# A change to a kernel

A Trainium2 kernel in raw Bass. Each change is traced through the code before it is run; then its result is given, and at the end why.

## The inputs

From the reference program:

~~~python
kernel_name = 'mk_flamingo_gated_d1_seqx_r4_3d1105'
~~~

The reference program's inputs, by name, type and shape:

~~~text
x: float32 [2, 512, 1024]
ctx_4096: float32 [2, 1024, 1024]
g_xattn: float32 [1]
g_ffn: float32 [1]
L0_xattn_x1_scale: float32 [1]
L0_xattn_x1_zp: float32 [1]
L0_xattn_x2_scale: float32 [1]
L0_xattn_x2_zp: float32 [1]
L0_ffn_W_gate: float32 [1024, 8]
L0_ffn_b_gate: float32 [8]
L0_ffn_W_e: float32 [8, 1024, 1024]
L0_ffn_b_e: float32 [8, 1024]
~~~

## The kernel

This version passes the check below. Parts that the changes do not touch are left out, as marked.

~~~python
import concourse.bass as bass
from concourse import mybir
from contextlib import ExitStack
def flamingo_gated_moe(nc, x, ctx_kv, small, W_gate, W_e, b_e, out):
    f32, f32r, bf16, f16 = mybir.dt.float32, mybir.dt.float32r, mybir.dt.bfloat16, mybir.dt.float16
    i32, u32, u8 = mybir.dt.int32, mybir.dt.uint32, mybir.dt.uint8
    ALU, ACT = mybir.AluOpType, mybir.ActivationFunctionType
    AX = mybir.AxisListType
    P = 128
    B, S, D = x.shape
    E = W_e.shape[0]
    KT = D // P
    NT = B * S // P
# ... lines 14 to 20 stand in the diff
    EPS = 1e-5
    WSZ = KT * D
    NCH = 4
    CK = KT // NCH
    CW = WSZ // NCH
    x_t = x.rearrange("b (n p) d -> (b n) p d", p=P)
    out_rows = out.rearrange("b s d -> (b s) d")
    out_t = out.rearrange("b (n p) d -> (b n) p d", p=P)
    ctx_t = ctx_kv.rearrange("b (k p) d -> (b k) p d", p=P)
    w_t = W_e.rearrange("e p k h -> p e k h")
    y_dram = nc.dram_tensor("y_scratch", (NT * P, D), f32, kind="Internal").ap()
    y_t = y_dram.rearrange("(n p) d -> n p d", p=P)
    NQ = 4
    QD = D // NQ
    QP = P // NQ
    y_quarters = y_dram.rearrange("t (q d) -> (t q) d", q=NQ)
    ctx = ExitStack()
    with ctx:
        def sb(name, shape, dt):
            return ctx.enter_context(nc.sbuf_tensor(name, shape, dt))
        def sem(name):
            return ctx.enter_context(nc.semaphore(name))
        KB = 1024
        arena = sb("arena", [P, 200 * KB], u8)
        base = nc.sbuf_base - 200 * KB
        def at(name, shape, dt, off):
            return nc.alloc_sbuf_tensor_at(name, shape, dt, offset=base + off)
        WHI, WLO, STG, YT, GB, RES, BIA = 0, 64 * KB, 128 * KB, 160 * KB, 176 * KB, 184 * KB, 192 * KB
        w_hi = at("w_hi", [P, 2 * WSZ], f32r, WHI)
        w_lo = at("w_lo", [P, 2 * WSZ], f32r, WLO)
        stage = at("stage", [P, KT, D], f32, STG)
        yT_hi = [at(f"yT_hi{q}", [P, KT, P], f32r, YT + 4 * KB * q) for q in range(2)]
        yT_lo = [at(f"yT_lo{q}", [P, KT, P], f32r, YT + 8 * KB + 4 * KB * q) for q in range(2)]
        y_rows = [at(f"y_rows{q}", [P, D], f32, GB + 4 * KB * q) for q in range(2)]
        res = [at(f"res{q}", [P, D], f32, RES + 4 * KB * q) for q in range(2)]
        bias = at("bias", [P, 2 * D], f32, BIA)
        xt = at("xt", [P, NT, D], f32, WHI + 32 * KB)
        q1T = at("q1T", [P, NT, KT, P], bf16, WLO + 16 * KB)
# ... lines 59 to 65 stand in the diff
        u8c = at("u8c", [P, 4, D], u8, RES)
        ident_b = sb("ident_b", [P, P], bf16)
        ident_f = sb("ident_f", [P, P], f32)
        ones_b = at("ones_b", [P, P], bf16, YT + 8 * KB)
        before = at("before", [P, P], bf16, YT + 8 * KB + 256)
        iota_f = at("iota_f", [P, 32], f32, YT + 8 * KB + 512)
        wg = at("wg", [P, KT, E], f32, YT + 10 * KB)
        tri = at("tri", [P, E + 1, E], f32, YT + 10 * KB + 256)
        iota_pe = at("iota_pe", [P, P, E], bf16, WLO + 32 * KB)
# ... lines 75 to 80 stand in the diff
        par = sb("par", [P, 6 + E], f32)
        bg = par[:, 6:6 + E]
        drv = sb("drv", [P, 16], f32)
        INV1, INV2, D1, D2, C1, C1D1, C1D2, C1KDD, C2, TX, TF, R1, R2, V1, V2, V3 = range(16)
# ... lines 85 to 87 left out
        def dv(c):
            return drv[:, c:c + 1]
# ... lines 90 to 93 left out
        lnv = sb("lnv", [P, 2, 6, NT], f32)
        STD, RST, T1, T2, AA, BB = range(6)
        rsum = sb("rsum", [P, NT], f32)
        lg = sb("lg", [P, TPB, E], f32)
        rank = sb("rank", [P, TPB, E], f32)
        sel = sb("sel", [P, NT + 1, E], bf16)
# ... lines 100 to 104 left out
        pL = sb("pL", [P, NT, E], bf16)
# ... lines 106 to 109 left out
        sv = at("sv", [P, 6, NS], f32, RES + 5 * KB)
        tokens = sb("tokens", [P, E * SPE], f32)
        tok_abs = sb("tok_abs", [P, E * SPE], f16)
# ... lines 113 to 122 stand in the diff
        ps = [ctx.enter_context(nc.psum_tensor(f"ps{i}", [P, HB * 512], f32)) for i in range(2)]
        ps_q = ctx.enter_context(nc.psum_tensor("ps_q", [P, KT, P], bf16))
        ps_y = ctx.enter_context(nc.psum_tensor("ps_y", [P, KT, P], f32))
        ps_s = ctx.enter_context(nc.psum_tensor("ps_s", [P, 512], f32))
        ps_c = ps_s[:, NT + NT * E:]
        ps_g = ps_q[:, :, :].rearrange("p k c -> p (k c)").bitcast(f32)
        ps_o = ps_s[:, :].bitcast(bf16).rearrange("p (k c) -> p k c", c=P)
# ... lines 130 to 138 stand in the diff
        s_ctx = [sem(f"ctx_landed{i}") for i in range(CB)]
        s_w = [sem(f"w_landed{c}") for c in range(NCH)]
        s_bias = [sem(f"bias_landed{q}") for q in range(2)]
# ... lines 142 to 147 left out
        s_v = sem("dve_step")
# ... lines 149 to 164 left out
        s_att = sem("attn_in_psum")
        s_xn = sem("x_new_ready")
        s_rp = sem("rowsums_in_psum")
# ... lines 168 to 175 stand in the diff
        s_lg = sem("logits_read")
        s_sel = sem("selection_ready")
        s_cnt = sem("counts_in_psum")
        s_pos = sem("positions_read")
# ... lines 180 to 185 stand in the diff
        s_idx = sem("indices_ready")
        s_qidx = sem("quarter_indices_ready")
        s_col = sem("columns_ready")
        s_tab = sem("schedule_ready")
        s_hi = sem("w_hi_done")
        s_lo = sem("w_lo_done")
        s_gi = sem("slot_indices_ready")
        s_pp = sem("params_step")
        s_perm = sem("first_rows_in_order")
        s_g = [sem(f"gathered{q}") for q in range(2)]
        s_tp = sem("slot_yT_in_psum")
        s_eh = sem("slot_yT_hi_ready")
        s_el = sem("slot_yT_lo_ready")
        s_mm = sem("slot_matmuls_done")
        s_free = sem("slot_psum_free")
        s_post = sem("slot_result_ready")
        s_sc = sem("slot_scattered")
# ... lines 203 to 223 left out
        def wait_quantised_x(eng, i):
            if i in ACT_X:
                eng.wait_ge(s_xq, ACT_X.index(i) + 1)
            else:
                eng.wait_ge(s_xqd, DVE_X.index(i) + 1)
        def wait_q1(eng, i):
            if i in POOL_Q1:
                eng.wait_ge(s_q1p, POOL_Q1.index(i) + 1)
            else:
                eng.wait_ge(s_q1, DVE_Q1.index(i) + 1)
        def wait_y(eng, i):
            eng.wait_ge(s_y, i + 1)
# ... lines 236 to 243 stand in the diff
            return n_used
        def entry(eng, field, slot, hi, lo=0):
            return eng.value_load(tab[0:1, bass.ds(slot + field, 1)], min_val=lo, max_val=hi)
        def settle(eng):
            eng.sem_inc(s_settled, 1)
        @block.sync
        def _(sp):
# ... lines 251 to 256 left out
            def load_w0(c):
                wait_quantised_ctx(sp, KT + 2 * c + 1)
                sp.dma_start(stage[:, CK * c:CK * (c + 1), :], w_t[:, 0, CK * c:CK * (c + 1), :]).then_inc(s_w[c], 16)
            def load_w1(c):
                sp.wait_ge(s_lo, c + 1)
                sp.dma_start(stage[:, CK * c:CK * (c + 1), :], w_t[:, 1, CK * c:CK * (c + 1), :]).then_inc(s_w[c], 16)
            def load_bias(e):
# ... lines 264 to 272 stand in the diff
            for k in (0, 1):
                load_ctx(k)
            load_x(2)
# ... lines 276 to 287 left out
            for i in range(2):
                store_y(i)
                load_w1(i)
            for i in range(2, TPB):
# ... lines 292 to 306 stand in the diff
                    settle(sp)
                    sp.wait_ge(s_lo, n * NCH - NCH + c + 1)
                    sp.dma_start(stage[:, CK * c:CK * (c + 1), :],
                                 w_t[:, bass.ds(n, 1), CK * c:CK * (c + 1), :].rearrange("p e k h -> p (e k) h")
                                 ).then_inc(s_w[c], 16)
                sp.wait_ge(s_post, entry(sp, BAS - 1, n, MAX_SLOTS, lo=1))
                settle(sp)
                for q in range(2):
                    with sp.If((n & 1) == q):
                        sp.dma_start(bias[:, q * D:(q + 1) * D],
# ... lines 317 to 322 stand in the diff
            pool.memset(ident_f[:, :], 0.0)
            pool.memset(ones_b[:, :], 1.0)
            pool.memset(before[:, :], 1.0)
# ... lines 326 to 355 left out
            def link(ins):
                n_steps[0] += 1
                ins.then_inc(s_pp, 1)
                pool.wait_ge(s_pp, n_steps[0])
# ... lines 360 to 398 left out
            pool.wait_ge(s_att, TPB)
            pool.iota(iota_pe[:, :, :], [[1, P], [0, E]], base=0, channel_multiplier=0,
# ... lines 401 to 448 stand in the diff
            def quantise_ctx(k):
                act.wait_ge(s_ctx[k % CB], 16 * (k // CB + 1))
                if k >= 4:
                    wait_centred_ctx(act, k - 4)
                act.activation(u8c[:, k % 4, :], stage[:, k % CB, :], ACT.Identity, scale=dv(INV2),
                               bias=par[:, 3:4]).then_inc(s_uc, 1)
            def std(which, i, n, count):
                act.wait_ge(s_var[which], count)
                act.activation(lnv[:, which, STD, i:i + n], mv[:, which, i:i + n, 1], ACT.Sqrt,
                               bias=eps[:, :]).then_inc(s_std[which], 1)
            def keep_q1T(i):
                act.wait_ge(s_qt, i + 1)
                act.activation(q1T[:, i, :, :], (ps_o if i in (1, 3, 5) else ps_q)[:, :, :], ACT.Copy).then_inc(s_qe, 1)
            def keep_colsum_hi(b):
                act.wait_ge(s_cp, b + 1)
# ... lines 464 to 473 stand in the diff
                if i in YT_AFTER_GATE:
                    act.wait_ge(s_gate, YT_AFTER_GATE[i] + 1)
                act.activation(yT[YT_HOME[i]][:, :, :], ps_y[:, :, :], ACT.Copy).then_inc(s_ye, 1)
            def split_hi0(c):
# ... lines 478 to 483 stand in the diff
                    wait_q1(act, i - 2)
                act.activation(u8x[:, i % 2, :], xt[:, i, :], ACT.Identity, scale=lnv[:, 0, AA, i:i + 1],
                               bias=lnv[:, 0, BB, i:i + 1]).then_inc(s_xq, 1)
# ... lines 487 to 547 left out
            keep_yT(5)
            std(1, 7, 1, 6)
# ... lines 550 to 593 stand in the diff
        def _(dve):
            n_steps = [0]
            def link(ins):
                n_steps[0] += 1
                ins.then_inc(s_v, 1)
                dve.wait_ge(s_v, n_steps[0])
            dve.sem_inc(s_free, 2)
# ... lines 601 to 660 left out
            def read_rowsums(b):
                dve.wait_ge(s_rp, b + 1)
                dve.tensor_scalar(rsum[:, b * TPB:(b + 1) * TPB], rows_in[b],
                                  dv(C1D2), dv(C1KDD), ALU.mult, ALU.add).then_inc(s_rs, 1)
# ... lines 665 to 683 left out
            def sign(g):
                a, e = GROUPS[g]
                n = e - a
                r = slice(a, e)
                u = lambda t: t[:, 0:n, :]
                link(dve.tensor_scalar(u(flip), sel[:, r, :], -2.0, 1.0, ALU.mult, ALU.add))
                dve.tensor_tensor(sgn[:, r, :], u(flip), tok1[:, r].unsqueeze(2).to_broadcast([P, n, E]), ALU.mult)
                link(dve.scalar_tensor_tensor(u(nback), u(rank), float(TOPK),
                                              back[:, r].unsqueeze(2).to_broadcast([P, n, E]), ALU.is_ge, ALU.mult))
            def positions(g):
                a, e = GROUPS[g]
# ... lines 695 to 700 stand in the diff
                link(dve.tensor_scalar(pH[:, r, :], u(pos), 1.0 / P, -0.498, ALU.mult, ALU.add))
                link(dve.scalar_tensor_tensor(pL[:, r, :], pH[:, r, :], -float(P), u(pos), ALU.mult, ALU.add))
            def slot_matrix(g):
                a, e = GROUPS[g]
                r = slice(a * E, e * E)
                per_slot = lambda t: t[:, a:e, :].rearrange("p i e -> p (i e)").unsqueeze(2).to_broadcast([P, (e - a) * E, SPE])
                link(dve.tensor_tensor(cmp[:, r, :], per_slot(pH),
                                       iota_f[:, 0:SPE].unsqueeze(1).to_broadcast([P, (e - a) * E, SPE]), ALU.is_equal))
                dve.tensor_tensor(R[:, r, :], cmp[:, r, :], per_slot(sgn), ALU.mult).then_inc(s_R, 1)
            def make_onehot(i):
                dve.tensor_tensor(onehot[i][:, :, :], pL[:, i, :].unsqueeze(1).to_broadcast([P, P, E]),
                                  iota_pe[:, :, :], ALU.is_equal).then_inc(s_oh, 1)
# ... lines 713 to 720 stand in the diff
                dve.tensor_tensor(w_lo[:, dst], stage[:, CK * c:CK * (c + 1), :].rearrange("p k h -> p (k h)"),
                                  w_hi[:, dst].bitcast(f32), ALU.subtract).then_inc(s_lo, 1)
# ... lines 723 to 768 left out
            select(0)
            scales(1, 6, 1, 5)
# ... lines 771 to 809 stand in the diff
            ends = base_[:, 1:E].unsqueeze(1).to_broadcast([P, NS, E - 1])
            starts = base_[:, 0:E - 1].unsqueeze(1).to_broadcast([P, NS, E - 1])
            per_expert = lambda a: a.unsqueeze(1).to_broadcast([P, NS, E - 1])
            link(dve.tensor_tensor(sc[:, 0], slot_no, ends, ALU.is_ge))
# ... lines 814 to 868 stand in the diff
            pe.wait_ge(s_const, 1)
            def keep_clock(n, into):
                for _ in range(n):
                    pe.matmul(into, ident_b[:, :], fill[:, :], start=True, stop=True)
# ... lines 873 to 906 left out
            def transpose_y(i):
                wait_y(pe, i)
                if i == 0:
                    pe.wait_ge(s_rs, 1)
# ... lines 911 to 919 stand in the diff
                        last = pe.matmul(rows_in[b][:, i % TPB:i % TPB + 1], q1T[:, i, k, :], ones_b[:, 0:1],
                                         start=(k == 0), stop=(k == KT - 1))
                last.then_inc(s_rp, 1)
            def gate(i):
                if i == 0:
                    pe.wait_ge(s_wg, 16)
# ... lines 926 to 935 stand in the diff
                                     start=(k == 0), stop=(k == KT - 1))
                last.then_inc(s_gate, 1)
            def counts(g):
                first, end = GROUPS[g]
                if end == NT:
                    end = NT + 1
                pe.wait_ge(s_sel, g + 1)
                if g:
                    pe.wait_ge(s_pos, g)
                cols = lambda a: ps_c[:, a * E:end * E].rearrange("p (i e) -> p i e", e=E)
                pe.matmul(cols(first), before[:, :], sel[:, first:end, :], start=True, stop=False)
                for j in range(min(end - 1, NT)):
# ... lines 948 to 954 stand in the diff
                    pe.wait_ge(s_oh, i + 1)
                    for e in range(E):
                        last = pe.matmul(ps_i[:, e * SPE:(e + 1) * SPE], onehot[i][:, :, e], R[:, i * E + e, :],
                                         start=False, stop=(i == NT - 1 and e == E - 1))
                if end == NT:
                    last.then_inc(s_idx_ps, 1)
# ... lines 961 to 1032 left out
            counts(0)
            fold(7)
            transpose_y(5)
# ... lines 1036 to 1072 stand in the diff
                    if k % CK == 0:
                        pe.wait_ge(s_lo, expert * NCH + (k // CK + 1))
                    for lhs, w in ((yT_hi, w_hi), (yT_hi, w_lo), (yT_lo, w_hi)):
                        for h in range(HB):
                            last = pe.matmul(ps[q][:, h * 512:(h + 1) * 512], lhs[q][:, k, :],
# ... lines 1078 to 1109 left out
~~~

## The check

Each version is built for the chip and then run in the instruction-level simulator with its race detector on. The run must end, and the outputs must be finite and agree with the reference within bounds. A version can fail by a data race, a semaphore race, a deadlock, NaN or inf, wrong values, a read of memory that it has not written, or a refusal by the build. The simulator fills memory that was never written with NaN and refuses most reads of bytes that still belong to an earlier tile.

## Change 1, to the kernel above

~~~diff
--- before.py
+++ after.py
@@ -14,7 +14,7 @@
     TPB = S // P
     HB = D // 512
     TOPK = 2
-    MAX_SLOTS = (TOPK * NT * P - E) // P + E
+    MAX_SLOTS = (TOPK * NT * P - E) // P + E + 1
     SPE = B * S // P
     NS = MAX_SLOTS + 4
     QMID = 128.0
@@ -59,7 +59,11 @@
         q2 = at("q2", [P, B * KT, D], bf16, WLO + 32 * KB)
         q1 = at("q1", [P, 4, D], bf16, BIA)
         yT = [at(f"yT{q}", [P, KT, P], f32, (YT, YT + 4 * KB, WLO + 40 * KB, WLO + 44 * KB)[q]) for q in range(4)]
-        y = [at(f"y{q}", [P, D], f32, GB + 4 * KB * q) for q in range(2)]
+        NY = 3
+        y = [at(f"y{q}", [P, D], f32, (GB, GB + 4 * KB, RES + 4 * KB)[q]) for q in range(NY)]
+        yE_hi = at("yE_hi", [P, KT, P], f32r, WLO + 56 * KB)
+        yE_lo = at("yE_lo", [P, KT, P], f32r, WLO + 60 * KB)
+        in_order = [at("in_order0", [P, D], f32, WLO + 60 * KB), res[0]]
         CB = KT
         cs = at("cs", [P, B, D], bf16, YT + 12 * KB)
         u8x = at("u8x", [P, 2, D], u8, WLO + 14 * KB)
@@ -75,6 +79,7 @@
         pw = at("pw", [P, 4, TPB, E, E], bf16, WLO + 34 * KB)
         cmp = at("cmp", [P, NT * E, SPE], f16, WLO + 36 * KB)
         R = at("R", [P, NT * E, SPE], f16, WLO + 37 * KB)
+        oh_first = [at(f"oh_first{b}", [P, TPB, P], bf16, WLO + 38 * KB + KB * b) for b in range(B)]
         onehot = [at(f"onehot{i}", [P, P, E], bf16, WLO + 40 * KB + 2 * KB * i) for i in range(NT)]
         tok1 = sb("tok1", [P, NT], f32)
         back = sb("back", [P, NT], f32)
@@ -113,10 +118,13 @@
         spread = at("spread", [P, NQ, P], f16, YT + 8 * KB + 768)
         quarter = sb("quarter", [P, 1], f32)
         svi = sb("svi", [P, NS], u8)
-        tab = sb("tab", [P, 4 * NS + E + 1], i32)
-        EXPERT, WOFF, NXT, COL, BAS = 0, NS, 2 * NS, 3 * NS, 4 * NS
-        idx = sb("idx", [P, E * SPE], u32)
-        weight = sb("weight", [P, E * SPE], f32)
+        tab = sb("tab", [P, 2 * NS + E + 1], i32)
+        PACK, COL, BAS = 0, NS, 2 * NS
+        PACK_MAX = E * SPE * E * E - 1
+        idx = sb("idx", [P, (E + 1) * SPE], u32)
+        weight = sb("weight", [P, (E + 1) * SPE], f32)
+        early = sb("early", [P, 12], f32)
+        FULL, NFULL, THR, A0, W0, A1, V1F, W1, N1 = range(9)
         qidx = sb("qidx", [P, (E + 1) * SPE, NQ], u32)
         gidx = sb("gidx", [P, 2, NQ], u32)
         sidx = sb("sidx", [P, 2], u32)
@@ -130,9 +138,12 @@
         ps_k = ps_y[:, :, :].rearrange("p k c -> p (k c)")
         ps_i = ps[1][:, 0:E * SPE]
         ps_r = ps[1][:, 512:512 + NQ * E * SPE]
+        first_in = ps_r[:, 0:1]
+        full_in = ps_s[:, 49:50]
+        second_in = ps_s[:, 50:52]
         rows_in = (ps_k[:, 0:TPB], ps_s[:, 0:TPB])
-        gates_in = (ps_s[:, NT:NT + TPB * E], ps_g[:, 0:TPB * E], ps[0][:, 0:E])
-        GROUPS = ((0, TPB), (TPB, NT - 1), (NT - 1, NT))
+        gates_in = (ps_s[:, NT:NT + TPB * E], ps_g[:, 0:TPB * E])
+        GROUPS = ((0, TPB), (TPB, NT))
         s_par = sem("small_inputs_landed")
         s_wg = sem("gate_landed")
         s_x = [sem(f"x_landed{i}") for i in range(NT)]
@@ -168,8 +179,9 @@
         s_rs = sem("rowsums_ready")
         s_y = sem("y_ready")
         s_oa = sem("x_new_with_rowsum")
+        s_oap = sem("x_new_with_rowsum_by_pool")
         s_oi = sem("x_new_stored")
-        s_ys = [sem(f"y_stored{q}") for q in range(2)]
+        s_ys = [sem(f"y_stored{q}") for q in range(NY)]
         s_yt = sem("yT_in_psum")
         s_ye = sem("yT_ready")
         s_gate = sem("gating_in_psum")
@@ -180,6 +192,10 @@
         s_iota = sem("positions_pattern_ready")
         s_oh = sem("onehots_ready")
         s_R = sem("slot_matrix_ready")
+        s_ohf = sem("first_onehots_ready")
+        s_fp = sem("first_rows_placed")
+        s_fx = sem("first_row_numbers_ready")
+        s_first = sem("first_rows_gathered")
         s_idx_ps = sem("indices_in_psum")
         s_abs = sem("token_numbers_ready")
         s_spread = sem("token_numbers_spread")
@@ -236,8 +252,8 @@
         def slab(i):
             return i % 2 if i < TPB else (i + 1) % 2
         def slots(eng, body):
-            n_used = eng.value_load(tab[0:1, BAS + E:BAS + E + 1], min_val=E, max_val=MAX_SLOTS)
-            with eng.Fori(0, (MAX_SLOTS + 1) // 2) as turn:
+            n_used = eng.value_load(tab[0:1, BAS + E:BAS + E + 1], min_val=E + 1, max_val=MAX_SLOTS)
+            with eng.Fori(1, (MAX_SLOTS + 1) // 2) as turn:
                 for q in range(2):
                     with eng.If(turn * 2 + q < n_used):
                         body(turn * 2 + q, q, turn)
@@ -264,9 +280,12 @@
                 sp.dma_start(bias[:, e * D:(e + 1) * D], b_e[e].partition_broadcast(P)).then_inc(s_bias[e], 16)
             def store_y(i):
                 wait_y(sp, i)
-                sp.dma_start(y_t[i], y[i % 2][:, :]).then_inc(s_ys[i % 2], 16)
+                sp.dma_start(y_t[i], y[i % NY][:, :]).then_inc(s_ys[i % NY], 16)
             def store_x_new(i):
-                sp.wait_ge(s_oa, i + 1)
+                if i < TPB:
+                    sp.wait_ge(s_oap, i + 1)
+                else:
+                    sp.wait_ge(s_oa, i - TPB + 1)
                 sp.dma_start(out_t[i], xt[:, i, :]).then_inc(s_oi, 16)
             for i in (0, 1):
                 load_x(i)
@@ -292,15 +311,18 @@
                 store_y(i)
             for i in range(TPB):
                 store_x_new(i)
+            store_y(4)
             sp.wait_ge(s_qt, NT)
             for e in range(2):
                 load_bias(e)
+            store_y(5)
+            load_w1(2)
+            store_y(6)
+            store_y(7)
+            load_w1(3)
             for i in range(TPB, NT):
-                store_y(i)
-            for i in range(TPB, NT - 2):
                 store_x_new(i)
-            load_w1(2)
-            load_w1(3)
+            sp.wait_ge(s_tab, 1)
             with sp.Fori(2, E) as n:
                 for c in range(NCH):
                     sp.wait_ge(s_hi, n * NCH - NCH + c + 1)
@@ -317,6 +339,12 @@
                                      b_e[bass.ds(n, 1), :].rearrange("a d -> (a d)").partition_broadcast(P)
                                      ).then_inc(s_bias[q], 16)
                 sp.nop()
+            n_used = sp.value_load(tab[0:1, BAS + E:BAS + E + 1], min_val=E + 1, max_val=MAX_SLOTS)
+            sp.wait_ge(s_sc, n_used * 16)
+            settle(sp)
+            sp.wait_ge(s_g[0], ((n_used + 2) >> 1) * (16 * NQ))
+            sp.wait_ge(s_g[1], ((n_used + 1) >> 1) * (16 * NQ) + 16)
+            settle(sp)
         @block.gpsimd
         def _(pool):
             pool.memset(ident_b[:, :], 0.0)
@@ -401,48 +429,63 @@
                       allow_small_or_imprecise_dtypes=True).then_inc(s_iota, 1)
             centre_q1(6)
             def add_rowsum(i):
-                pool.wait_ge(s_rs, i // TPB + 1)
+                pool.wait_ge(s_rs, 1)
                 wait_y(pool, i)
-                pool.tensor_scalar(xt[:, i, :], xt[:, i, :], rsum[:, i:i + 1], 1.0, ALU.add, ALU.mult).then_inc(s_oa, 1)
-            for i in range(NT):
-                add_rowsum(i)
-            for i in (NT - 2, NT - 1):
-                pool.wait_ge(s_oa, i + 1)
-                pool.dma_start(out_t[i], xt[:, i, :]).then_inc(s_sc, 16)
+                pool.tensor_scalar(xt[:, i, :], xt[:, i, :], rsum[:, i:i + 1], 1.0, ALU.add, ALU.mult).then_inc(s_oap, 1)
+            def split_lo0(c):
+                pool.wait_ge(s_hi, c + 1)
+                pool.wait_ge(s_rs, c - 1)
+                pool.wait_ge(s_att, TPB * (c - 1))
+                pool.wait_ge(s_lo, c)
+                dst = slice(c * CW, (c + 1) * CW)
+                pool.tensor_tensor(w_lo[:, dst], stage[:, CK * c:CK * (c + 1), :].rearrange("p k h -> p (k h)"),
+                                   w_hi[:, dst].bitcast(f32), ALU.subtract).then_inc(s_lo, 1)
             def gather(q):
                 for b in range(NQ):
                     pool.indirect_dma_start(out=y_rows[q][:, b * QD:(b + 1) * QD], out_offset=None, in_=y_quarters[:, :],
                                             in_offset=bass.IndirectOffsetOnAxis(ap=gidx[:, q, b:b + 1], axis=0)
                                             ).then_inc(s_g[q], 16)
-            for q in range(2):
-                pool.wait_ge(s_ys[q], 16 * NT // 2)
-            pool.wait_ge(s_idx, 1)
-            pool.indirect_dma_start(out=y_rows[0][:, :], out_offset=None, in_=y_dram[:, :],
-                                    in_offset=bass.IndirectOffsetOnAxis(ap=idx[:, 0:1], axis=0)).then_inc(s_g[0], 16)
+            for i in range(TPB):
+                add_rowsum(i)
+            split_lo0(2)
+            for i in range(TPB - 1, TPB - 1 - NY, -1):
+                pool.wait_ge(s_ys[i % NY], 16 * (i // NY + 1))
+            pool.wait_ge(s_fx, 1)
+            pool.indirect_dma_start(out=res[0][:, :], out_offset=None, in_=y_dram[:, :],
+                                    in_offset=bass.IndirectOffsetOnAxis(ap=sidx[:, 0:1], axis=0)).then_inc(s_first, 16)
+            split_lo0(3)
+            for i in range(NT - 1, NT - 1 - NY, -1):
+                pool.wait_ge(s_ys[i % NY], 16 * (i // NY + 1))
+            pool.wait_ge(s_fx, 2)
+            pool.indirect_dma_start(out=y_rows[1][:, :], out_offset=None, in_=y_dram[:, :],
+                                    in_offset=bass.IndirectOffsetOnAxis(ap=sidx[:, 1:2], axis=0)).then_inc(s_g[1], 16)
             pool.wait_ge(s_gi, 1)
+            gather(0)
+            pool.wait_ge(s_oi, 16 * NT)
+            def scatter(q):
+                pool.indirect_dma_start(out=out_rows[:, :],
+                                        out_offset=bass.IndirectOffsetOnAxis(ap=sidx[:, q:q + 1], axis=0),
+                                        in_=res[q][:, :], in_offset=None, compute_op=ALU.add).then_inc(s_sc, 16)
+            pool.wait_ge(s_gi, 2)
             gather(1)
-            pool.wait_ge(s_gi, 2)
-            pool.wait_ge(s_perm, 2)
+            pool.wait_ge(s_post, 1)
+            scatter(0)
+            pool.wait_ge(s_gi, 3)
             gather(0)
-            pool.wait_ge(s_oi, 16 * (NT - 2))
-            pool.wait_ge(s_sc, 32)
+            pool.wait_ge(s_sc, 16)
+            pool.wait_ge(s_post, 2)
+            scatter(1)
             def step(slot, q, turn):
-                pool.wait_ge(s_gi, slot * 2 + 3)
+                pool.wait_ge(s_gi, slot + 2)
                 settle(pool)
                 gather(1 - q)
-                pool.wait_ge(s_gi, slot * 2 + 4)
-                pool.wait_ge(s_sc, slot * 16 + 32)
+                pool.wait_ge(s_sc, slot * 16)
                 settle(pool)
                 pool.wait_ge(s_post, slot + 1)
                 settle(pool)
-                pool.indirect_dma_start(out=out_rows[:, :],
-                                        out_offset=bass.IndirectOffsetOnAxis(ap=sidx[:, q:q + 1], axis=0),
-                                        in_=res[q][:, :], in_offset=None, compute_op=ALU.add).then_inc(s_sc, 16)
+                scatter(q)
             pool.wait_ge(s_tab, 1)
-            n = slots(pool, step)
-            pool.wait_ge(s_sc, n * 16 + 32)
-            pool.wait_ge(s_g[0], ((n + 2) >> 1) * (16 * NQ) + 16)
-            pool.wait_ge(s_g[1], ((n + 3) >> 1) * (16 * NQ))
+            slots(pool, step)
         @block.scalar
         def _(act):
             act.dma_start(par[:, :], small.partition_broadcast(P)).then_inc(s_par, 16)
@@ -464,10 +507,10 @@
                 act.activation(cs[:, b, :], (ps_k if b == 0 else ps[0])[:, :], ACT.Copy).then_inc(s_csh, 1)
             def normalise(i):
                 act.wait_ge(s_ab[1], SCALE2[i])
-                if i >= 2:
-                    act.wait_ge(s_ys[i % 2], 16 * (i // 2))
-                    act.wait_ge(s_yt, i - 1)
-                act.activation(y[i % 2][:, :], xt[:, i, :], ACT.Identity, scale=lnv[:, 1, AA, i:i + 1],
+                if i >= NY:
+                    act.wait_ge(s_ys[i % NY], 16 * (i // NY))
+                    act.wait_ge(s_yt, i - NY + 1)
+                act.activation(y[i % NY][:, :], xt[:, i, :], ACT.Identity, scale=lnv[:, 1, AA, i:i + 1],
                                bias=lnv[:, 1, BB, i:i + 1]).then_inc(s_y, 1)
             def keep_yT(i):
                 act.wait_ge(s_yt, i + 1)
@@ -478,6 +521,9 @@
                 act.wait_ge(s_w[c], 16)
                 act.activation(w_hi[:, c * CW:(c + 1) * CW], stage[:, CK * c:CK * (c + 1), :].rearrange("p k h -> p (k h)"),
                                ACT.Copy).then_inc(s_hi, 1)
+            def add_rowsum(i):
+                act.wait_ge(s_rs, 2)
+                act.activation(xt[:, i, :], xt[:, i, :], ACT.Identity, bias=rsum[:, i:i + 1]).then_inc(s_oa, 1)
             def quantise_x(i):
                 act.wait_ge(s_ab[0], i // 2 + 1)
                 if i >= 2:
@@ -550,44 +596,51 @@
             keep_yT(6)
             normalise(7)
             keep_yT(7)
-            def evacuate_hi(slot, q):
-                act.activation(yT_hi[q][:, :, :], ps_y[:, :, :], ACT.Copy).then_inc(s_eh, 1)
-            def pick_rows(slot, q):
-                col = entry(act, COL, slot, (E + 1) * SPE - 1)
+            def evacuate_hi(slot, into):
+                act.wait_ge(s_tp, slot + 1)
+                act.activation(into[:, :, :], ps_y[:, :, :], ACT.Copy).then_inc(s_eh, 1)
+            def pick_rows(q, col):
                 act.activation(gidx[:, q, :], qidx[:, bass.ds(col, 1), :].rearrange("p c b -> p (c b)"),
                                ACT.Copy).then_inc(s_gi, 1)
+            def split_hi(c, half, chunk):
+                act.wait_ge(s_w[c], chunk)
+                act.activation(w_hi[:, bass.ds(half * WSZ + c * CW, CW)],
+                               stage[:, CK * c:CK * (c + 1), :].rearrange("p k h -> p (k h)"),
+                               ACT.Copy).then_inc(s_hi, 1)
+            def put_in_order(slot, rows):
+                for h in range(HB):
+                    act.activation(in_order[slot][:, h * 512:(h + 1) * 512].rearrange("p (k q c) -> p k q c", q=NQ, c=QP),
+                                   rows[:, :].rearrange("p (q k c) -> p k q c", q=NQ, c=QP)[:, h * KT // 2:(h + 1) * KT // 2],
+                                   ACT.Copy).then_inc(s_perm, 1)
+            for i in range(TPB, NT - 1):
+                add_rowsum(i)
+            act.wait_ge(s_first, 16)
+            put_in_order(0, res[0])
+            add_rowsum(NT - 1)
+            evacuate_hi(0, yE_hi)
+            act.wait_ge(s_g[1], 16)
+            put_in_order(1, y_rows[1])
+            evacuate_hi(1, yT_hi[1])
+            act.wait_ge(s_col, 1)
+            cols = [act.value_load(tab[0:1, COL + i:COL + i + 1], min_val=0, max_val=(E + 1) * SPE - 1) for i in (2, 3)]
             act.wait_ge(s_qidx, 1)
-            act.wait_ge(s_col, 1)
-            pick_rows(1, 1)
-            pick_rows(2, 0)
-            act.wait_ge(s_g[0], 16)
-            for h in range(HB):
-                act.activation(res[0][:, h * 512:(h + 1) * 512].rearrange("p (k q c) -> p k q c", q=NQ, c=QP),
-                               y_rows[0][:, :].rearrange("p (q k c) -> p k q c", q=NQ, c=QP)[:, h * KT // 2:(h + 1) * KT // 2],
-                               ACT.Copy).then_inc(s_perm, 1)
-            act.wait_ge(s_tp, 1)
-            evacuate_hi(0, 0)
+            pick_rows(0, cols[0])
+            pick_rows(1, cols[1])
+            act.wait_ge(s_oi, 16 * NT)
+            for c in range(NCH):
+                split_hi(c, 1, 32)
+            evacuate_hi(2, yT_hi[0])
             act.wait_ge(s_tab, 1)
-            act.wait_ge(s_oi, 16 * (NT - 2))
-            act.wait_ge(s_sc, 32)
+            pick_rows(0, act.value_load(tab[0:1, COL + 4:COL + 5], min_val=0, max_val=(E + 1) * SPE - 1))
             def step(slot, q, turn):
-                act.wait_ge(s_mm, slot + 1)
-                nxt = entry(act, NXT, slot, E - 1)
-                def split_hi(c):
-                    act.wait_ge(s_w[c], nxt * 16 + 16)
-                    act.activation(w_hi[:, bass.ds((nxt & 1) * WSZ + c * CW, CW)],
-                                   stage[:, CK * c:CK * (c + 1), :].rearrange("p k h -> p (k h)"),
-                                   ACT.Copy).then_inc(s_hi, 1)
-                act.wait_ge(s_tp, slot + 2)
-                evacuate_hi(slot + 1, 1 - q)
-                pick_rows(slot + 3, 1 - q)
-                act.wait_ge(s_sc, slot * 16 + 16)
+                act.wait_ge(s_mm, slot)
                 settle(act)
-                col = entry(act, COL, slot, E * SPE - 1)
-                act.activation(sidx[:, q:q + 1], idx[:, bass.ds(col, 1)], ACT.Copy).then_inc(s_gi, 1)
+                nxt = (entry(act, PACK, slot, PACK_MAX) >> 3) & (E - 1)
+                evacuate_hi(slot + 1, yT_hi[1 - q])
+                pick_rows(1 - q, entry(act, COL, slot + 3, (E + 1) * SPE - 1))
                 with act.If(nxt > 0):
                     for c in range(NCH):
-                        split_hi(c)
+                        split_hi(c, nxt & 1, nxt * 16 + 16)
                 act.nop()
             slots(act, step)
         @block.vector
@@ -695,6 +748,8 @@
                 r = slice(a, e)
                 u = lambda t: t[:, 0:e - a, :]
                 dve.wait_ge(s_cnt, g + 1)
+                if g == 0:
+                    dve.tensor_scalar(fl(FULL), full_in, float(P), None, ALU.is_ge)
                 dve.tensor_tensor(u(pos), u(nback), ps_c[:, a * E:e * E].rearrange("p (i e) -> p i e", e=E),
                                   ALU.add).then_inc(s_pos, 1)
                 dve.wait_ge(s_pos, g + 1)
@@ -713,8 +768,32 @@
             def x_stats(i):
                 dve.wait_ge(s_x[i], 16)
                 stats(0, i, i // 2 + 1 if i % 2 else 0)
-            def evacuate_lo(q):
-                dve.tensor_tensor(yT_lo[q][:, :, :], ps_y[:, :, :], yT_hi[q][:, :, :].bitcast(f32),
+            def first_onehot(b):
+                r = slice(b * TPB, (b + 1) * TPB)
+                dve.tensor_tensor(oh_first[b][:, :, :], pL[:, r, 0:1].to_broadcast([P, TPB, P]),
+                                  iota_pe[:, :, 0].unsqueeze(1).to_broadcast([P, TPB, P]), ALU.is_equal).then_inc(s_ohf, 1)
+            def fl(c):
+                return early[:, c:c + 1]
+            def rows_of(q, tokens_in, magnitude):
+                link(dve.scalar_tensor_tensor(fl(magnitude), tokens_in, -1.0, tokens_in, ALU.mult, ALU.max))
+                dve.tensor_scalar(sidx[:, q:q + 1], fl(magnitude), 1.0, -1.0, ALU.max, ALU.add).then_inc(s_fx, 1)
+            def first_rows():
+                dve.wait_ge(s_fp, 1)
+                link(dve.tensor_copy(fl(V1F), first_in))
+                rows_of(0, fl(V1F), A0)
+                dve.tensor_scalar(fl(W0), fl(V1F), 0.0, dv(C2), ALU.is_lt, ALU.mult)
+                dve.tensor_scalar(fl(NFULL), fl(FULL), -1.0, 1.0, ALU.mult, ALU.add)
+                link(dve.tensor_scalar(fl(THR), fl(FULL), float(S), -float(S), ALU.mult, ALU.add))
+            def second_rows():
+                dve.wait_ge(s_fp, 2)
+                link(dve.tensor_scalar(fl(N1), second_in[:, 1:2], fl(FULL), None, ALU.mult))
+                link(dve.scalar_tensor_tensor(fl(V1F), second_in[:, 0:1], fl(NFULL), fl(N1), ALU.mult, ALU.add))
+                rows_of(1, fl(V1F), A1)
+                dve.tensor_scalar(fl(W1), fl(V1F), fl(THR), dv(C2), ALU.is_lt, ALU.mult)
+            def evacuate_lo(slot, into):
+                dve.wait_ge(s_eh, slot + 1)
+                hi = yE_hi if into is yE_lo else yT_hi[yT_lo.index(into)]
+                dve.tensor_tensor(into[:, :, :], ps_y[:, :, :], hi[:, :, :].bitcast(f32),
                                   ALU.subtract).then_inc(s_el, 1)
             def split_lo(c, chunk_no, dst):
                 dve.wait_ge(s_hi, chunk_no)
@@ -771,39 +850,32 @@
             sign(0)
             positions(0)
             dve.wait_ge(s_iota, 1)
-            make_onehot(0)
             x_new(7)
             stats(1, 7, 6)
-            make_onehot(1)
+            first_onehot(0)
             slot_matrix(0)
             scales(1, 7, 1, 6)
-            make_onehot(2)
-            make_onehot(3)
+            first_rows()
+            for i in range(TPB):
+                make_onehot(i)
+            read_rowsums(1)
             select(1)
             sign(1)
             positions(1)
+            first_onehot(1)
+            slot_matrix(1)
             make_onehot(4)
-            read_rowsums(1)
+            second_rows()
             make_onehot(5)
-            slot_matrix(1)
-            select(2)
             make_onehot(6)
-            sign(2)
-            positions(2)
-            slot_matrix(2)
             make_onehot(7)
-            dve.wait_ge(s_idx_ps, 1)
-            link(dve.tensor_copy(tokens[:, :], ps_i))
-            dve.scalar_tensor_tensor(tok_abs[:, :], tokens[:, :], -1.0, tokens[:, :], ALU.mult, ALU.max).then_inc(s_abs, 1)
+            evacuate_lo(0, yE_lo)
             count, base_, rest = cnt[:, 0, :], cnt[:, 1, :], cnt[:, 2, :]
-            dve.wait_ge(s_abs, 1)
-            dve.tensor_scalar(idx[:, :], tok_abs[:, :], 1.0, -1.0, ALU.max, ALU.add).then_inc(s_idx, 1)
             link(dve.tensor_scalar(cnt8[:, :], ps_c[:, NT * E:(NT + 1) * E], 1.0 / P, 0.494, ALU.mult, ALU.add))
             link(dve.tensor_scalar(count[:, 0:E], cnt8[:, :], 1.0, None, ALU.max))
-            dve.wait_ge(s_spread, 1)
-            dve.tensor_scalar(qidx[:, 0:E * SPE, :].rearrange("p c b -> p b c"), ps_r.rearrange("p (b c) -> p b c", b=NQ),
-                              float(NQ), quarter[:, :], ALU.mult, ALU.add).then_inc(s_qidx, 1)
-            dve.tensor_scalar(rest[:, 0:E], count[:, 0:E], -1.0, float(SPE), ALU.mult, ALU.add)
+            link(dve.tensor_scalar(count[:, 0:1], count[:, 0:1], fl(NFULL), 2.0, ALU.add, ALU.max))
+            link(dve.tensor_scalar(rest[:, 0:E], count[:, 0:E], -1.0, float(SPE), ALU.mult, ALU.add))
+            dve.tensor_tensor(rest[:, 0:1], rest[:, 0:1], fl(NFULL), ALU.add)
             link(dve.tensor_tensor(tri9[:, :, :], tri[:, :, :], count[:, 0:E].unsqueeze(1).to_broadcast([P, E + 1, E]), ALU.mult))
             link(dve.tensor_reduce(base_[:, 0:E + 1], tri9[:, :, :], axis=AX.X, op=ALU.add))
             slot_no = iota_f[:, 0:NS].unsqueeze(2).to_broadcast([P, NS, E - 1])
@@ -814,55 +886,74 @@
             dve.tensor_reduce(sv[:, 0, :], sc[:, 0], axis=AX.X, op=ALU.add)
             link(dve.tensor_tensor(sc[:, 1], sc[:, 0], per_expert(rest[:, 0:E - 1]), ALU.mult))
             link(dve.tensor_reduce(sv[:, 1, :], sc[:, 1], axis=AX.X, op=ALU.add))
-            dve.tensor_tensor(tab[:, COL:COL + NS], sv[:, 1, :], iota_f[:, 0:NS], ALU.add).then_inc(s_col, 1)
+            link(dve.scalar_tensor_tensor(sv[:, 2, :], sv[:, 1, :], fl(NFULL), iota_f[:, 0:NS], ALU.subtract, ALU.add))
+            dve.tensor_copy(tab[:, COL:COL + NS], sv[:, 2, :]).then_inc(s_col, 1)
+            dve.wait_ge(s_idx_ps, 1)
+            link(dve.tensor_copy(tokens[:, :], ps_i))
+            dve.scalar_tensor_tensor(tok_abs[:, :], tokens[:, :], -1.0, tokens[:, :], ALU.mult, ALU.max).then_inc(s_abs, 1)
             link(dve.tensor_tensor(sc[:, 0], slot_no, starts, ALU.is_equal))
             link(dve.tensor_tensor(sc[:, 1], sc[:, 0], per_expert(iota_f[:, 1:E]), ALU.mult))
             link(dve.tensor_reduce(sv[:, 4, :], sc[:, 1], axis=AX.X, op=ALU.add))
-            dve.tensor_copy(tab[:, NXT:NXT + NS], sv[:, 4, :])
-            dve.tensor_scalar(weight[:, :], tokens[:, :], 0.0, dv(C2), ALU.is_lt, ALU.mult)
-            link(dve.tensor_scalar(svi[:, :], sv[:, 0, :], 0.5, -0.25, ALU.mult, ALU.add))
-            link(dve.tensor_copy(sv[:, 2, :], svi[:, :]))
-            link(dve.scalar_tensor_tensor(sv[:, 3, :], sv[:, 2, :], -2.0, sv[:, 0, :], ALU.mult, ALU.add))
-            dve.tensor_copy(tab[:, EXPERT:EXPERT + NS], sv[:, 0, :])
-            dve.tensor_scalar(tab[:, WOFF:WOFF + NS], sv[:, 3, :], float(WSZ), None, ALU.mult)
+            dve.wait_ge(s_spread, 1)
+            dve.tensor_scalar(qidx[:, 0:E * SPE, :].rearrange("p c b -> p b c"), ps_r.rearrange("p (b c) -> p b c", b=NQ),
+                              float(NQ), quarter[:, :], ALU.mult, ALU.add).then_inc(s_qidx, 1)
+            link(dve.scalar_tensor_tensor(sv[:, 3, :], sv[:, 4, :], float(E), sv[:, 0, :], ALU.mult, ALU.add))
+            dve.scalar_tensor_tensor(tab[:, PACK:PACK + NS], sv[:, 2, :], float(E * E), sv[:, 3, :], ALU.mult, ALU.add)
             dve.tensor_copy(tab[:, BAS:BAS + E + 1], base_[:, 0:E + 1]).then_inc(s_tab, 1)
+            dve.wait_ge(s_abs, 1)
+            dve.tensor_scalar(idx[:, 0:E * SPE], tok_abs[:, :], 1.0, -1.0, ALU.max, ALU.add).then_inc(s_idx, 1)
+            dve.tensor_scalar(weight[:, 0:E * SPE], tokens[:, :], 0.0, dv(C2), ALU.is_lt, ALU.mult)
             dve.wait_ge(s_idx, 1)
             dve.wait_ge(s_tab, 1)
             def turn_rows(q, quartered):
-                dve.wait_ge(s_g[q], quartered * (16 * NQ) + (16 if q == 0 else 0))
+                dve.wait_ge(s_g[q], quartered * (16 * NQ) + 16 * q)
                 settle(dve)
                 dve.transpose(ps_y[:, :, :].rearrange("p k (b r) -> p k b r", b=NQ),
                               y_rows[q][:, :].rearrange("p (b k r) -> p k b r", b=NQ, k=KT)).then_inc(s_tp, 1)
-            dve.wait_ge(s_eh, 1)
-            evacuate_lo(0)
-            for c in range(NCH // 2, NCH):
-                split_lo(c, c + 1, slice(c * CW, (c + 1) * CW))
-            dve.wait_ge(s_el, 1)
+            def add_bias(q, half):
+                dve.tensor_tensor(res[q][:, :], ps[q][:, :], bias[:, bass.ds(half * D, D)], ALU.add).then_inc(s_free, 1)
+            def weigh(q, by):
+                dve.tensor_scalar(res[q][:, :], res[q][:, :], 0.0, by, ALU.max, ALU.mult).then_inc(s_post, 1)
+            def split_lo1(c):
+                split_lo(c, NCH + c + 1, slice(WSZ + c * CW, WSZ + (c + 1) * CW))
+            evacuate_lo(1, yT_lo[1])
+            split_lo1(0)
+            dve.wait_ge(s_bias[0], 16)
+            dve.wait_ge(s_mm, 1)
+            add_bias(0, 0)
+            dve.wait_ge(s_free, 3)
+            weigh(0, fl(W0))
+            split_lo1(1)
+            turn_rows(0, 1)
+            evacuate_lo(2, yT_lo[0])
+            split_lo1(2)
+            dve.wait_ge(s_el, 3)
             turn_rows(1, 1)
-            dve.wait_ge(s_oi, 16 * (NT - 2))
-            dve.wait_ge(s_sc, 32)
+            split_lo1(3)
+            dve.wait_ge(s_mm, 2)
+            add_bias(1, 0)
+            dve.wait_ge(s_free, 4)
+            weigh(1, fl(W1))
             def step(slot, q, turn):
-                nxt = entry(dve, NXT, slot, E - 1)
-                dve.wait_ge(s_eh, slot + 2)
-                evacuate_lo(1 - q)
+                pack = entry(dve, PACK, slot, PACK_MAX)
+                expert, nxt, col = pack & (E - 1), (pack >> 3) & (E - 1), pack >> 6
+                evacuate_lo(slot + 1, yT_lo[1 - q])
                 dve.wait_ge(s_el, slot + 2)
-                turn_rows(q, turn + 1 + q)
+                turn_rows(q, turn + 1)
                 with dve.If(nxt > 0):
                     for c in range(NCH):
                         split_lo(c, nxt * NCH + c + 1, bass.ds((nxt & 1) * WSZ + c * CW, CW))
-                woff = entry(dve, WOFF, slot, WSZ)
-                expert = entry(dve, EXPERT, slot, E - 1)
                 for b in range(2):
-                    with dve.If(woff == b * WSZ):
+                    with dve.If((expert & 1) == b):
                         dve.wait_ge(s_bias[b], ((expert + 2) >> 1) * 16)
                         settle(dve)
-                col = entry(dve, COL, slot, E * SPE - 1)
-                dve.wait_ge(s_mm, slot + 2)
-                dve.wait_ge(s_sc, slot * 16 + 16)
-                dve.tensor_tensor(res[q][:, :], ps[q][:, :], bias[:, bass.ds(woff >> 3, D)], ALU.add).then_inc(s_free, 1)
+                dve.wait_ge(s_sc, slot * 16 - 16)
+                settle(dve)
+                dve.tensor_copy(sidx[:, q:q + 1], idx[:, bass.ds(col, 1)])
+                dve.wait_ge(s_mm, slot + 1)
+                add_bias(q, expert & 1)
                 dve.wait_ge(s_free, slot + 3)
-                dve.tensor_scalar(res[q][:, :], res[q][:, :], 0.0, weight[:, bass.ds(col, 1)],
-                                  ALU.max, ALU.mult).then_inc(s_post, 1)
+                weigh(q, weight[:, bass.ds(col, 1)])
             slots(dve, step)
         @block.tensor
         def _(pe):
@@ -911,9 +1002,11 @@
                 if i >= 1:
                     pe.wait_ge(s_ye, i)
                 for k in range(KT):
-                    last = pe.transpose(ps_y[:, k, :], y[i % 2][:, k * P:(k + 1) * P], ident_f[:, :])
+                    last = pe.transpose(ps_y[:, k, :], y[i % NY][:, k * P:(k + 1) * P], ident_f[:, :])
                 last.then_inc(s_yt, 1)
             def rowsums(b):
+                if b:
+                    pe.wait_ge(s_pos, 1)
                 for i in range(b * TPB, (b + 1) * TPB):
                     pe.wait_ge(s_qe, i + 1)
                     for k in range(KT):
@@ -926,10 +1019,8 @@
                     pe.wait_ge(s_qe, 6)
                 if i == TPB:
                     pe.wait_ge(s_qe, NT)
-                if i == NT - 1:
-                    pe.wait_ge(s_xn, NT)
                 pe.wait_ge(s_ye, i + 1)
-                g = i // TPB + i // (NT - 1)
+                g = i // TPB
                 into = gates_in[g][:, (i - GROUPS[g][0]) * E:(i - GROUPS[g][0] + 1) * E]
                 for k in range(KT):
                     last = pe.matmul(into, yT[YT_HOME[i]][:, k, :], wg[:, k, :],
@@ -948,7 +1039,40 @@
                     a = max(first, j + 1)
                     last = pe.matmul(cols(a), ones_b[:, :], sel[:, j:j + 1, :].to_broadcast([P, end - a, E]),
                                      start=False, stop=(j == min(end - 1, NT) - 1))
+                if g == 0:
+                    for j in range(TPB):
+                        last = pe.matmul(full_in, ones_b[:, :], sel[:, j, 0:1], start=(j == 0), stop=(j == TPB - 1))
                 last.then_inc(s_cnt, 1)
+            def place_first():
+                pe.wait_ge(s_ohf, 1)
+                pe.wait_ge(s_R, 1)
+                pe.wait_ge(s_xn, NT - 1)
+                for i in range(TPB):
+                    for c in (0, TPB):
+                        last = pe.matmul(first_in, oh_first[0][:, i, :], R[:, i * E, c:c + 1],
+                                         start=(i == 0 and c == 0), stop=(i == TPB - 1 and c == TPB))
+                last.then_inc(s_fp, 1)
+            def place_second():
+                pe.wait_ge(s_ohf, 2)
+                pe.wait_ge(s_R, 2)
+                for i in range(NT):
+                    last = pe.matmul(second_in, oh_first[i // TPB][:, i % TPB, :], R[:, i * E, 0:2],
+                                     start=(i == 0), stop=(i == NT - 1))
+                last.then_inc(s_fp, 1)
+            def turn_first(slot):
+                for k in range(KT):
+                    if k % (KT // HB) == 0:
+                        pe.wait_ge(s_perm, slot * HB + 1 + k // (KT // HB))
+                    last = pe.transpose(ps_y[:, k, :], in_order[slot][:, k * P:(k + 1) * P], ident_f[:, :])
+                last.then_inc(s_tp, 1)
+            def products(q, lhs, w, first, end):
+                for k in range(first, end):
+                    for h in range(HB):
+                        last = pe.matmul(ps[q][:, h * 512:(h + 1) * 512], lhs[:, k, :],
+                                         w[:, k * D + h * 512:k * D + (h + 1) * 512],
+                                         start=(k == 0 and w is w_hi and lhs in (yE_hi, yT_hi[1])),
+                                         stop=(k == KT - 1 and lhs in (yE_lo, yT_lo[1])))
+                return last
             def place_rows(g, first, end):
                 pe.wait_ge(s_R, g + 1)
                 for i in range(first, end):
@@ -1036,37 +1160,56 @@
             gate(4)
             transpose_y(6)
             gate(5)
+            place_first()
             gate(6)
             pe.wait_ge(s_xn, NT - 1)
             pe.matmul(ps_i.rearrange("p (a b) -> p a b", b=E), ones_b[:, :],
                       sel[:, NT:NT + 1, :].to_broadcast([P, SPE, E]), start=True, stop=False)
-            place_rows(0, 0, 2)
             transpose_y(7)
             rowsums(1)
+            place_rows(0, 0, 1)
+            gate(7)
+            place_rows(0, 1, 3)
+            pe.wait_ge(s_ye, NT)
             counts(1)
-            gate(7)
-            place_rows(0, 2, TPB)
-            counts(2)
-            place_rows(1, TPB, NT - 1)
-            place_rows(2, NT - 1, NT)
-            keep_clock(2, ps[0][:, 512:1024])
+            turn_first(0)
+            place_rows(0, 3, TPB)
+            pe.wait_ge(s_xn, NT)
+            pe.wait_ge(s_hi, NCH)
+            pe.wait_ge(s_eh, 1)
+            products(0, yE_hi, w_hi, 0, 3)
+            place_second()
+            products(0, yE_hi, w_hi, 3, KT)
+            pe.wait_ge(s_lo, 2)
+            products(0, yE_hi, w_lo, 0, 2)
+            place_rows(1, 4, 5)
+            products(0, yE_hi, w_lo, 2, 4)
+            place_rows(1, 5, 6)
+            pe.wait_ge(s_lo, 3)
+            products(0, yE_hi, w_lo, 4, 6)
+            place_rows(1, 6, 7)
+            pe.wait_ge(s_lo, 4)
+            products(0, yE_hi, w_lo, 6, KT)
+            place_rows(1, 7, NT)
+            pe.wait_ge(s_el, 1)
+            products(0, yE_lo, w_hi, 0, 3)
             pe.wait_ge(s_abs, 1)
             for b in range(NQ):
                 last = pe.matmul(ps_r[:, b * E * SPE:(b + 1) * E * SPE], spread[:, b, :], tok_abs[:, :], start=True, stop=True)
             last.then_inc(s_spread, 1)
-            keep_clock(14, ps[0][:, 512:1024])
-            for k in range(KT):
-                if k % (KT // 2) == 0:
-                    pe.wait_ge(s_perm, 1 + k // (KT // 2))
-                last = pe.transpose(ps_y[:, k, :], res[0][:, k * P:(k + 1) * P], ident_f[:, :])
-            last.then_inc(s_tp, 1)
-            keep_clock(6, ps[0][:, 512:1024])
+            products(0, yE_lo, w_hi, 3, 5)
+            turn_first(1)
+            products(0, yE_lo, w_hi, 5, KT).then_inc(s_mm, 1)
+            pe.wait_ge(s_qidx, 1)
+            pe.wait_ge(s_eh, 2)
+            products(1, yT_hi[1], w_hi, 0, KT)
+            products(1, yT_hi[1], w_lo, 0, KT)
+            pe.wait_ge(s_el, 2)
+            products(1, yT_lo[1], w_hi, 0, KT).then_inc(s_mm, 1)
             pe.wait_ge(s_tab, 1)
-            pe.wait_ge(s_idx_ps, 1)
-            pe.sem_inc(s_mm, 1)
             def step(slot, q, turn):
-                expert = entry(pe, EXPERT, slot, E - 1)
-                woff = entry(pe, WOFF, slot, WSZ)
+                expert = entry(pe, PACK, slot, PACK_MAX) & (E - 1)
+                woff = (expert & 1) * WSZ
                 pe.wait_ge(s_free, slot + 1)
                 pe.wait_ge(s_el, slot + 1)
                 for k in range(KT):
~~~

### Trace

1. Hunks in order.
- MAX_SLOTS rises by one.
- `y` becomes three buffers, with `y[2]` at RES + 4 KB; `yE_hi`, `yE_lo`, `in_order[0]` are added in WLO + 56..64 KB.
- `oh_first` is added at WLO + 38 KB.
- `tab` is packed into PACK, COL, BAS; `idx` and `weight` grow; `early` is added.
- `first_in`, `full_in`, `second_in` are PSUM columns; gating goes from three groups to two.
- `s_oap`, `s_ohf`, `s_fp`, `s_fx`, `s_first` are added; `s_ys` has three members.
- `slots` starts at turn 1.
- SP stores are reordered and SP takes the final waits.
- Pool adds the row sums of tiles 0..3, splits `w_lo` chunks 2 and 3, and gathers slots 0 and 1 early.
- ACT adds the other row sums and puts the first rows in order.
- DVE gets `first_rows`, `second_rows`, a reordered schedule computation and two slots outside the loop.
- PE gets the early placements and the products of slots 0 and 1.

2. Sizes. The masks `& (E - 1)`, shifts by 3 and 6, and `E * E` require E = 8. The map of `yT`, `xt` and the weights gives D = 1024, KT = 8; NT = 8, TPB = 4. MAX_SLOTS = 2040 // 128 + 8 + 1 = 24 and NS = 28. `Fori(1, 12)` gives slots 2..23. The largest COL entry is slot + 3 = 26, below 28.

3. PSUM columns. `gates_in[0]` is `ps_s` 8..39, `full_in` 49, `second_in` 50..51, and `ps_c` starts at 72, so nothing overlaps. The Trainium skill's PSUM page says a starting matmul clears the written bits of the whole bank. Does one cut an open group? In `counts(0)` the count group ends before `full_in` starts, and `place_second` is contiguous after `counts(1)`. `ps_i` stays open in bank 0 of `ps[1]`, while `first_in` is in bank 1 and `products(0, ...)` use `ps[0]`. It closes.

4. Bank conflicts in `ps_s`. `rowsums(1)` waits `s_pos` 1, behind the read of `full_in`. `counts(1)` waits `s_sel` 2, and `select(1)` follows `read_rowsums(1)` on DVE. `place_second` waits `s_R` 2, behind `positions(1)`. The read for `cnt8` follows `second_rows`, which waits `s_fp` 2.

5. Normalise with three buffers. Tile 3 uses `y[0]` and waits `s_ys[0]` 16 and `s_yt` 1. Tile 5 uses `y[2]` and waits `s_ys[2]` 16. Tile 7 uses `y[1]` and waits `s_ys[1]` 32, after stores 1 and 4. Store 4 follows `store_x_new(0..3)`, which need only `s_rs` 1 and y 0..3 from Pool. No cycle appears in the printed waits.

6. Weight chunks. Chunk 2 of `w_lo` is WLO + 16..24 KB, the `q1T` of tiles 0..3; Pool waits `s_rs` 1 and `s_att` 4. Chunk 3 waits `s_rs` 2 and `s_att` 8. `split_lo1(0..2)` overwrite `R`, `oh_first` and the one-hots after DVE's `dve.wait_ge(s_idx_ps, 1)`. `split_lo1(3)` overwrites `yE_hi` and `yE_lo` after `dve.wait_ge(s_mm, 1)`. These are ordered.

7. Gathers. The q = 0 gathers are slots 2, 4, ... up to n + 2, (n + 2) >> 1 of them; q = 1 has (n + 1) >> 1 plus the single 16. The final SP waits match. The first gather names all of `y_dram` while tiles 4..7 may still be being stored. Its token numbers come from `oh_first[0]` and tiles 0..3 only, so the rows actually read are those whose stores it waits for. Whether a detector takes the whole operand is not settled by the code.

8. Reuse of `y[2]`. It holds [P, 1024] f32 at RES + 4096..8191 bytes. `res[1]` has the same place, and unchanged `sv = at("sv", [P, 6, NS], f32, RES + 5 * KB)` has 6 × 28 × 4 = 672 bytes at RES + 5120..5791, inside `y[2]`. Before the change `y` lay only in GB, so `sv` met no `y` buffer. Tiles 2 and 5 use `y[2]`. Is every reader of tile 5 finished before DVE writes `sv`?

9. The readers of tile 5 are PE's transpose and SP's `sp.dma_start(y_t[i], y[i % NY][:, :]).then_inc(s_ys[i % NY], 16)`. The transpose is closed: `s_yt`, ACT's `keep_yT(5)`, and later PE steps precede `place_first`, for which DVE waits. The store signals completion only by raising `s_ys[2]` to 32.

10. Waiters for 32 on `s_ys[2]`: `normalise(8)` does not exist and `normalise(5)` asks 16. Pool's first loop runs i = 3, 2, 1 and asks `s_ys[2]` only 16 (tile 2). Pool's second loop runs i = 7, 6, 5 and asks 32, but after `split_lo0(3)` and before the gather that raises `s_g[1]`.

11. DVE's path to `sv`: `second_rows()` waits `s_fp` 2; `make_onehot(5..7)` follow; `evacuate_lo(0, yE_lo)` waits `s_eh` 1; then the counts; then `dve.tensor_reduce(sv[:, 0, :], sc[:, 0], ...)`. `s_eh` 1 comes from ACT after `act.wait_ge(s_first, 16)`, `put_in_order(0, ...)` and PE's `turn_first(0)`. `s_first` is Pool's first gather, with only 16 asked of `s_ys[2]`. `s_g[1]` is waited for on ACT only after `evacuate_hi(0, yE_hi)`. `s_idx_ps` is waited for on DVE after the first `sv` writes.

12. Might another SP event carry the order? After store 4, SP issues the bias loads, store 5, `load_w1(2)`, stores 6 and 7, `load_w1(3)` and the late `store_x_new`. The waits seen for those (`s_w` 32, `s_bias`, `s_oi` 128, `s_ys` 48) all come later than `s_eh` 1 on ACT, or after the `sv` writes on DVE, or in Pool's second loop. So neither the completion nor the issue of store 5 precedes the `sv` write by any semaphore. The DMA page of the Trainium skill makes the full completion increment the order an author has. The DVE main sequence from line 771 is printed without gaps up to `sv`; `select(1)` is left out, but it is an older helper and the store semaphores with these counts are new.

13. Remaining places. `sidx[:, q]` for slots 0 and 1 is rewritten only in step after `s_sc` (slot − 1) × 16, so it is held. `in_order[1] = res[0]` is written by ACT after `evacuate_hi(0, yE_hi)`, which waits `s_tp` 1, raised by PE's `turn_first(0)` behind the `s_perm` of the first reordering; `weigh(0, ...)` follows `s_mm` 1, after `turn_first(1)`. Both close.

14. Ranking. The certain fault is the unordered pair: the SP store reading `y[2]` for tile 5, and the DVE write of `sv` over the same bytes. The gather beside later stores is only a possible second. Values would probably survive in time, but the missing order stands on every schedule, so the forecast is a data race in SBUF.

Verdict before the run: it fails with a data race (chance of passing: 13 in 100).

### Result

The version failed with a data race.

~~~text
RaceCondition: Single-core race (core 0)
WRITE(sc_97) without proper synchronization with prior op READ(y2_71) that updates y_stored2 to 32, but this WRITE only waited on y_stored2 >= 16. The prior op is SDMA packets on HWDGE queue of SP (qSPDynamicHW) engines 0,1,2,3,4,5,6,7,8,9,10,11,12,13,14,15 (#42 on engine 0).
Prior Instruction I-170 :  SP DMACopy wait:S[y_ready]>=6 out=[dt.float32@y_scratch_set+655360:[[1024, 128], [1, 1024]]] in=[dt.float32@y2_71_set:[[1024, 128], [1, 1024]]] queue=qSPDynamicHW mode=Copy oob_is_err=True cce_op=AluOpType.bypass single_packet=False ant_dge_precooked=True  update:S[y_stored2]+=16
Current Instruction I-1405 : DVE TensorTensor wait:S[dve_step]>=100 out=[dt.float32@sc_97_set:[[392, 128], [1, 196]]] in=[dt.float32@iota_f_80_set:[[32, 128], [1, 28], [0, 7]], dt.float32@cnt_set+10:[[54, 128], [0, 28], [1, 7]]] op=AluOpType.is_ge  update:S[dve_step]++1
~~~

## Trying a fix

Steps 8 to 11 found this fault. The READ of `y2_71` is `store_y(5)`, which raises `y_stored2` to 32. The WRITE of `sc_97` is DVE's first `sc[:, 0]` write, just before the `sv` of step 8. It inherits only the 16 that Pool asked, so DVE needs 32 before it.

~~~diff
--- before.py
+++ after.py
@@ -880,4 +880,5 @@
             link(dve.tensor_reduce(base_[:, 0:E + 1], tri9[:, :, :], axis=AX.X, op=ALU.add))
             slot_no = iota_f[:, 0:NS].unsqueeze(2).to_broadcast([P, NS, E - 1])
+            dve.wait_ge(s_ys[2], 32)
             ends = base_[:, 1:E].unsqueeze(1).to_broadcast([P, NS, E - 1])
             starts = base_[:, 0:E - 1].unsqueeze(1).to_broadcast([P, NS, E - 1])
~~~

Tiles 2 and 5 are the only stores on `s_ys[2]`, so 32 means both reads of `y[2]` have ended before `sc` and then `sv` are written. Store 5 needs the eighth-tile chain of neither schedule nor slots, only `s_y` 6 and earlier SP work, so a deadlock is unlikely. The remaining risk is a later fault hidden so far, such as the whole-operand gather of step 7 or an order in the slot loop. Chance of passing: 76 in 100.

The patched version passed the check.

The pass confirms that one DVE wait closes the reported pair and that no further fault shows in the check; the patched version was not run on a chip. It cures the fault, since the later `sc` and `sv` writes stand behind it too. DVE gives up only its freedom to run ahead of tile 5's store. The same wait on ACT before `evacuate_hi(0, yE_hi)` would also reach DVE, untried.

## Why change 1 failed

The rule, from the Trainium skill's DMA page, is that the full completion increment is the order available: until a store's own increment has arrived, or that of a later DMA on the same queue and the same SDMA engines, its source bytes may still be unread. Before the change both `y` buffers lay in GB, apart from the schedule scratch, so no such wait was needed. A chip could therefore store overwritten rows of tile 5; how likely is not run.

The trace in hindsight. Steps 8 to 12 decided it and hold. The pair named in step 14, "the DVE write of `sv`", is a later one; the reported first write is `sc`, whose declaration is left out. Step 7 left open whether the detector takes the whole operand of the first gather. The patched version still has that gather beside later stores and passed, so the check does not object to it.

To carry over. When a rotation gains a buffer placed over other scratch, list every later writer of those bytes and check that each is ordered behind every reader of the buffer. For a DMA that reads it, a wait for its full completion count gives that order; an earlier count of the same semaphore does not.
